# A change to a kernel

A Trainium2 kernel in raw Bass. Each change is traced through the code before it is run; then its result is given, and at the end why.

## The inputs

From the reference program:

~~~python
kernel_name = 'mk_decoder_preln_d2_seqx_r4_22b0cf'
~~~

The reference program's inputs, by name, type and shape:

~~~text
x: float32 [4, 1024, 256]
ctx_1024: float32 [4, 154, 256]
L0_attn_qkv_w: float32 [256, 768]
L0_attn_qkv_b: float32 [768]
L0_attn_w1_write: float32 [256, 64]
L0_attn_w2_write: float32 [256, 64]
L0_attn_w1_read: float32 [256, 64]
L0_attn_w2_read: float32 [256, 64]
L0_attn_kv_geo_w: float32 [256, 512]
L0_attn_out_w: float32 [256, 256]
L0_attn_out_b: float32 [256]
L0_attn_kv_gate: float32 []
L0_attn_mem_scale: float32 [16]
L0_attn_decay_logits: float32 [16]
L0_xattn_Wq: float32 [256, 256]
L0_xattn_bq: float32 [256]
L0_xattn_Wk: float32 [256, 256]
L0_xattn_bk: float32 [256]
L0_xattn_Wv: float32 [256, 256]
L0_xattn_bv: float32 [256]
L0_xattn_Wo: float32 [256, 256]
L0_xattn_bo: float32 [256]
L0_ffn_w1: float32 [1024, 256]
L0_ffn_conv_w: float32 [1024, 1, 3]
L0_ffn_conv_b: float32 [1024]
L0_ffn_w2: float32 [256, 1024]
L1_attn_w_in: float32 [768, 256]
L1_attn_b_in: float32 [768]
L1_attn_w_out: float32 [256, 256]
L1_attn_b_out: float32 [256]
L1_xattn_Wq: float32 [256, 256]
L1_xattn_bq: float32 [256]
L1_xattn_Wk: float32 [256, 256]
L1_xattn_bk: float32 [256]
L1_xattn_Wv: float32 [256, 256]
L1_xattn_bv: float32 [256]
L1_ffn_router_w: float32 [16, 256]
L1_ffn_router_bias: float32 [16]
L1_ffn_up_proj: float32 [16, 256, 128]
L1_ffn_gate_proj: float32 [16, 256, 128]
L1_ffn_down_proj: float32 [16, 128, 256]
L1_ffn_sh_gate: float32 [256, 256]
L1_ffn_sh_up: float32 [256, 256]
L1_ffn_sh_down: float32 [256, 256]
~~~

## The kernel

This version passes the check below. Parts that the changes do not touch are left out, as marked.

~~~python
import math
from contextlib import ExitStack, contextmanager
import numpy as np
import concourse.bass as bass
import concourse.mybir as mybir
F32 = mybir.dt.float32
BF16 = mybir.dt.bfloat16
U32 = mybir.dt.uint32
ALU = mybir.AluOpType
ACT = mybir.ActivationFunctionType
AX = mybir.AxisListType
P = 128
B, T, D, S = 4, 1024, 256, 154
NT = T // P
KD = D // P
H, DH = 16, 16
HG = 4
NG = H // HG
GW = HG * DH
HP = P // HG
HALF = 512
PARTS = 6
NR = PARTS * DH
NM = 3
HID = 1024
NH = HID // P
NE, ED = 16, 128
PAIRS = 21
CR = 7 * H
CTX = (128, S - 128)
FULL = (128,) * NT
ROUND = 12582912.0
LN_EPS = 1e-5
NEG = -1e30
J_SIGN = (1.0, -1.0, 1.0, 1.0, -1.0, 1.0)
class Token:
    def __init__(self, sem, count, loops):
        self.sem, self.count, self.loops = sem, count, loops
class Counts:
    def __init__(self, nc, per_trip):
        self.nc, self.per_trip = nc, per_trip
        self.count, self.loops, self.made, self.waited = {}, (), 0, {}
    def add(self, sem, n):
        self.count[sem] = self.count.get(sem, 0) + n
        return Token(sem, self.count[sem], self.loops)
    @contextmanager
    def loop(self, trips):
        number, self.made = self.made, self.made + 1
        before = dict(self.count)
        with self.nc.Fori(0, trips) as i:
            self.loops += ((i, number),)
            self.waited = {}
            yield i
            self.loops = self.loops[:-1]
        self.waited = {}
        each = {s: c - before.get(s, 0) for s, c in self.count.items() if c != before.get(s, 0)}
        each = {s.name: n for s, n in each.items()}
        self.per_trip[number] = each
        for s in self.count:
            self.count[s] = before.get(s, 0) + trips * each.get(s.name, 0)
    def wait(self, engine, who, token):
        assert self.loops[:len(token.loops)] == token.loops, "a token of a loop that has ended"
        key = (who, token.sem.name)
        if key in self.waited and self.waited[key] >= (len(token.loops), token.count):
            return
        self.waited[key] = (len(token.loops), token.count)
        value = token.count
        for i, number in token.loops:
            n = self.per_trip.get(number, {}).get(token.sem.name, 0)
            if n:
                value = i * n + value
        engine.wait_ge(token.sem, value)
        if value is not token.count:
            engine.sem_inc(self.carrier, 1)
    @contextmanager
    def fresh_loop(self, trips, engines):
        def restart():
            self.nc.all_engine_barrier()
            for e, sems in engines:
                for s in sems:
                    e.sem_clear(s)
            self.nc.all_engine_barrier()
            self.count, self.waited = {}, {}
            for e, sems in engines[:-1]:
                e.sem_inc(sems[0], 1)
                self.add(sems[0], 1)
# ... lines 87 to 90 left out
class Engine:
    def __init__(self, counts, engine, sem):
        self.counts, self.engine, self.sem = counts, engine, sem
        engine.sem_inc(sem, 1)
        counts.add(sem, 1)
    def after(self, *tokens):
        for t in tokens:
            if t is not None:
                self.counts.wait(self.engine, self.sem.name, t)
    def done(self, instruction):
        instruction.then_inc(self.sem, 1)
        return self.counts.add(self.sem, 1)
    def now(self):
        return self.counts.add(self.sem, 0)
    def own(self, instruction):
        t = self.done(instruction)
        self.after(t)
        return t
class Ring:
    def __init__(self, n, width=1, first=0):
        self.n, self.width, self.first, self.at, self.free = n, width, first, 0, [None] * n
    def take(self, engine):
        slot = self.at % self.n
        self.at += 1
        if self.free[slot] is not None:
            engine.after(self.free[slot])
        self.free[slot] = None
        return slot
    def release(self, slot, token):
        self.free[slot] = token
    def place(self, slot):
        return self.first + slot * self.width
class Area:
    def __init__(self, whole, words):
        self.whole, self.words, self.at = whole, words, 0
    def reset(self):
        self.at = 0
    def take(self, *shape, dtype=F32):
        n = math.prod(shape)
        words = n if dtype == F32 else n // 2
        assert self.at + words <= self.words, (self.at + words, self.words)
        v = self.whole[:, self.at:self.at + words]
        self.at += words
        if dtype != F32:
            v = v.bitcast(dtype)
        if len(shape) == 1:
            return v
        names = "abcde"[:len(shape)]
        sizes = dict(zip(names[1:], shape[1:]))
        return v.rearrange(f"p ({' '.join(names)}) -> p {' '.join(names)}", **sizes)
def spread(ap, axis, n):
    v = ap.unsqueeze(axis)
    shape = list(v.shape)
    shape[axis] = n
    return v.broadcast_to(shape)
def widen(ap, n):
    shape = list(ap.shape)
    shape[-1] = n
    return ap.broadcast_to(shape)
def build_program(nc, io, per_trip):
    c = Counts(nc, per_trip)
    ctx = ExitStack()
    with ctx:
        sem = lambda name: ctx.enter_context(nc.semaphore(name))
        sb = lambda name, *shape, dtype=F32: ctx.enter_context(nc.sbuf_tensor(name, [P, *shape], dtype))
        pe = Engine(c, nc.tensor, sem("pe_done"))
        act = Engine(c, nc.scalar, sem("act_done"))
        dve = Engine(c, nc.vector, sem("dve_done"))
# ... lines 159 to 161 left out
        sem_comb, sem_out = sem("combine_stored"), sem("out_stored")
        c.carrier = sem("register_waits")
        sp = nc.sync
        owned = [(e.engine, (e.sem,)) for e in (pe, act, dve, pool)] + \
            [(sp, (sem_x, sem_row, *sem_expert, sem_comb, sem_out))]
        def load(dst, src, s):
            sp.dma_start(dst, src).then_inc(s, 16)
            return c.add(s, 16)
        def sp_after(*tokens):
            for t in tokens:
                c.wait(sp, "sp", t)
        psum = ctx.enter_context(nc.psum_tensor("psum", [P, 8, HALF], F32))
        bank = lambda k: psum[:, k, :]
        banks = lambda k, n: psum[:, k:k + n, :]
        resident = {}
# ... lines 177 to 179 left out
        ident = resident["ident"]
        ident_bf = sb("ident_bf", P, dtype=BF16)
        ones = sb("ones", P)
        w1q = sb("w1q", KD, HID, dtype=BF16)
# ... lines 184 to 188 left out
        xn = sb("xn", NT, D)
        xT = sb("xT", KD, 1 + T)
        ctxT = sb("ctxT", KD, S)
        gate = sb("gate", NT, H)
        small = sb("small", 512)
        words = (nc.sbuf_bytes_remaining - 256) // 4
        area = Area(sb("work", words), words)
        def phase():
            nc.all_engine_barrier()
            area.reset()
        for name, t in resident.items():
            last = load(t[tuple(slice(None) for _ in t.shape)], io["r_" + name], sem_const)
        w1f = area.take(KD, HID)
        w2f = area.take(NH, D)
        load(w1f, io["w1T"], sem_const)
        last = load(w2f, io["w2T"], sem_const)
        dve.after(last)
        dve.done(nc.vector.tensor_copy(ident_bf[:, :], ident[:, :]))
        dve.own(nc.vector.memset(ones[:, :], 1.0))
        dve.done(nc.vector.memset(xT[:, :, 0:1], 0.0))
        for k, (w, wq) in enumerate(((w1f, w1q), (w2f, w2q))):
            flat = w.rearrange("p a b -> p (a b)")
            out = wq[:, :, :].rearrange("p a b -> p (a b)")
            summed = dve.done(nc.vector.tensor_reduce(small[:, k:k + 1], flat, AX.X, ALU.add,
                                                      apply_absolute_value=True))
            pe.after(summed)
            total = pe.done(nc.tensor.matmul(bank(k)[:, 0:1], ones[:, :], small[:, k:k + 1],
                                             start=True, stop=True))
            dve.after(total)
            mean = wscale[:, k:k + 1]
            dve.own(nc.vector.tensor_scalar(mean, bank(k)[:, 0:1], 1.0 / (D * HID), 1e-5,
                                            ALU.mult, ALU.max))
            dve.own(nc.vector.reciprocal(small[:, 2 + k:3 + k], mean))
            dve.own(nc.vector.tensor_scalar(flat, flat, small[:, 2 + k:3 + k], ROUND, ALU.mult, ALU.add))
            dve.own(nc.vector.tensor_scalar(flat, flat, ROUND, -1.0, ALU.subtract, ALU.max))
            dve.own(nc.vector.tensor_scalar(out, flat, 1.0, None, ALU.min))
        act.after(last)
        a = act.done(nc.scalar.activation(decay[0:CR, :], resident["logit_rows"][0:CR, :], ACT.Sigmoid))
        a = act.done(nc.scalar.activation(small[:, 16:32], resident["logits"][:, :], ACT.Sigmoid))
        dve.after(a)
        dve.own(nc.vector.tensor_tensor(mem_decay[:, :], small[:, 16:32], resident["mem_scale"][:, :], ALU.mult))
        def square_root(v, n, eps, at):
            s0, s1, s2 = (small[:, at + j * n:at + (j + 1) * n] for j in range(3))
            t = dve.own(nc.vector.tensor_scalar(s2, v, eps, None, ALU.add))
            act.after(t)
            t = act.done(nc.scalar.activation(s0, s2, ACT.Sqrt))
            dve.after(t)
            dve.own(nc.vector.tensor_scalar(s0, s0, 1e-18, None, ALU.max))
            dve.own(nc.vector.reciprocal(s1, s0))
            dve.own(nc.vector.tensor_tensor(s1, s1, s2, ALU.mult))
            dve.own(nc.vector.tensor_tensor(s0, s0, s1, ALU.add))
            dve.own(nc.vector.tensor_scalar(s0, s0, 0.5, None, ALU.mult))
            return s0
        def layer_norm():
            stats, mv = small[:, 128:128 + 6 * NT], small[:, 192:192 + 2 * NT]
            for i in range(NT):
                t = dve.done(nc.vector.bn_stats(stats[:, 6 * i:6 * i + 6], x[:, i, :]))
# ... lines 246 to 248 left out
            dve.after(t)
            mv2 = mv.rearrange("p (i two) -> p two i", two=2)
            root = square_root(mv2[:, 1, :], NT, LN_EPS, 256)
            rstd = small[:, 320:320 + NT]
            dve.own(nc.vector.reciprocal(rstd, root))
            return [dve.done(nc.vector.tensor_scalar(xn[:, i, :], x[:, i, :], mv[:, 2 * i:2 * i + 1],
                                                     rstd[:, i:i + 1], ALU.subtract, ALU.mult))
                    for i in range(NT)]
        def turn_xn(ready):
            for j in range(NT // 2):
                pe.after(ready[2 * j + 1])
                for a in range(2):
                    for k in range(KD):
                        ins = nc.tensor.transpose(bank(j)[:, (2 * a + k) * P:(2 * a + k + 1) * P],
                                                  xn[:, 2 * j + a, k * P:(k + 1) * P], ident[:, :])
                turned = pe.done(ins)
                act.after(turned)
                dst = xT[:, :, 1 + 2 * P * j:1 + 2 * P * (j + 1)].rearrange("p k (a c) -> p a k c", a=2)
                for a in range(2):
                    act.done(nc.scalar.copy(dst[:, a], bank(j)[:, 2 * a * P:2 * (a + 1) * P]
                                            .rearrange("p (k c) -> p k c", k=KD)))
        def norm_phase():
            turn_xn(layer_norm())
            phase()
        def x_tile(i, k):
            return xT[:, k, 1 + P * i:1 + P * (i + 1)]
        def ctx_tile(i, k):
            return ctxT[:, k, P * i:P * i + CTX[i]]
        def project(out, tile, rows, w, ready=None):
            for k in range(KD):
                ins = nc.tensor.matmul(out, tile(k), w[:, k, :], start=(k == 0), stop=(k == KD - 1))
            return pe.done(ins)
        def add_bias(dst, src, bias, token, ring, slot):
            dve.after(token)
            t = dve.done(nc.vector.tensor_tensor(dst, src, bias, ALU.add))
            ring.release(slot, t)
            return t
        def attention(q_all, k_all, v_all, keys, causal, oT):
            ns = len(keys)
            nk = sum(keys)
            first_rows, rows = NR, NR + NM
            parts = [area.take(NT * HG, PARTS, DH, dtype=BF16) for _ in range(2)]
            ahead = [area.take(HG, T, dtype=BF16) for _ in range(2)]
            qT, kT = (area.take(HG, T, dtype=BF16) for _ in range(2))
            V = area.take(ns, HG, HP)
            probs = area.take(4, 2, HALF)
            low = area.take(HALF)
            idle = xn[:, :, :].rearrange("p i d -> p (i d)").rearrange("p (four i d) -> p four i d", four=4, i=NT)
            tops = small[:, 0:2 * HG * NT].rearrange("p (h i two) -> p h i two", h=HG, two=2)
            top, top_rest = small[:, 64:96], small[:, 96:128]
            top_bf = small[:, 128:128 + 48].bitcast(BF16).rearrange("p (a b) -> p a b", b=NM)
            pool.own(nc.gpsimd.memset(kT[NR:rows, :, :], 1.0))
            pool.own(nc.gpsimd.memset(V, 1.0))
            dve.own(nc.vector.memset(small[:, 0:2 * HG * NT], -3e38))
            def split(e, g):
                eng, ops = (dve, nc.vector) if e == 0 else (pool, nc.gpsimd)
                src, n = ((q_all, NT), (k_all, ns))[e]
                flat, r = (idle[:, 2 * e + j, 0:n, :].rearrange("p i (h d) -> p (i h) d", d=DH) for j in range(2))
                part = parts[e][:, 0:n * HG]
                high, mid, last = ((0, 1, 2), (3, 4), 5) if e == 0 else ((0, 3, 5), (1, 4), 2)
                eng.own(ops.tensor_copy(idle[:, 2 * e, 0:n, :], src[:, :, bass.ds(g * GW, GW)]))
                copy = lambda at, v: eng.done(ops.tensor_copy(part[:, :, at, :], v))
                eng.after(copy(high[0], flat))
                eng.after(eng.done(ops.tensor_tensor(r, flat, part[:, :, high[0], :], ALU.subtract)))
                eng.after(copy(mid[0], r))
                eng.done(ops.tensor_tensor(part[:, :, last, :], r, part[:, :, mid[0], :], ALU.subtract))
                for at in high[1:]:
                    copy(at, part[:, :, high[0], :])
                return copy(mid[1], part[:, :, mid[0], :])
            def first_pass(made, copied):
                ring = Ring(2, first=4)
                turned, last = [], []
                def turn(e, h):
                    def piece():
                        sizes = FULL if e == 0 else keys
                        pe.after(made[e])
                        slot = ring.take(pe)
                        dst = bank(ring.place(slot)).bitcast(BF16)
                        for i, size in enumerate(sizes):
                            src = parts[e][0:size, i * HG + h].rearrange("p a b -> p (a b)")
                            ins = nc.tensor.transpose(dst[0:NR, i * P:i * P + size], src, ident_bf[0:size, 0:size])
                        act.after(pe.done(ins), *copied)
                        t = act.done(nc.scalar.copy(ahead[e][0:NR, h, 0:sum(sizes)], dst[0:NR, 0:sum(sizes)]))
                        ring.release(slot, t)
                        turned.append(t)
                    return piece
                def largest(i, h, part, s0, n, masked):
                    def piece():
                        slot = ring.take(pe)
                        pe.after(*turned)
                        dst = bank(ring.place(slot))[:, 0:n]
                        ins = nc.tensor.matmul(dst, ahead[0][0:NR, h, i * P:(i + 1) * P], ahead[1][0:NR, h, s0:s0 + n],
                                               start=True, stop=True)
                        dve.after(pe.done(ins))
                        out = tops[:, h, i, part:part + 1]
                        if masked:
                            w = n - masked
                            dve.own(nc.vector.tensor_tensor(dst[:, masked:n], dst[:, masked:n], resident["tri"][:, 0:w], ALU.add))
                        t = dve.done(nc.vector.tensor_reduce(out, dst, AX.X, ALU.max))
                        ring.release(slot, t)
                        last[:] = [t]
                    return piece
                def negate():
                    dve.after(*last)
                    dve.own(nc.vector.tensor_reduce(top, small[:, 0:2 * HG * NT].rearrange("p (a two) -> p a two", two=2),
                                                    AX.X, ALU.max, negate=True))
                    dve.own(nc.vector.tensor_copy(top_bf[:, :, 0], top))
                    dve.own(nc.vector.tensor_tensor(top_rest, top, top_bf[:, :, 0], ALU.subtract))
                    dve.own(nc.vector.tensor_copy(top_bf[:, :, 1], top_rest))
                    last[:] = [dve.done(nc.vector.tensor_tensor(top_bf[:, :, 2], top_rest, top_bf[:, :, 1], ALU.subtract))]
                def turn_top(h):
                    def piece():
                        pe.after(*last)
                        slot = ring.take(pe)
                        dst = bank(ring.place(slot)).bitcast(BF16)
                        for i in range(NT):
                            ins = nc.tensor.transpose(dst[NR:rows, i * P:(i + 1) * P], top_bf[:, h * NT + i, :], ident_bf[:, :])
                        act.after(pe.done(ins))
                        t = act.done(nc.scalar.copy(ahead[0][NR:rows, h, :], dst[NR:rows, 0:T]))
                        ring.release(slot, t)
                    return piece
                pieces = [turn(e, h) for h in range(HG) for e in (0, 1)]
                for h in range(HG):
                    for i in range(NT):
                        n = min(P * (i + 1), nk) if causal else nk
                        for part, s0 in enumerate(range(0, n, HALF)):
                            w = min(HALF, n - s0)
                            diag = causal and P * i < nk and s0 + w == n
                            if diag and P * i == s0:
                                pieces.append(masked_whole(i, h, part, s0, w, ring, turned, last))
                            else:
                                pieces.append(largest(i, h, part, s0, w, P * i - s0 if diag else 0))
                return pieces + [negate] + [turn_top(h) for h in range(HG)]
            def masked_whole(i, h, part, s0, n, ring, turned, last):
                def piece():
                    slot = ring.take(pe)
                    pe.after(*turned)
                    dst = bank(ring.place(slot))[:, 0:n]
                    ins = nc.tensor.matmul(dst, ahead[0][0:NR, h, i * P:(i + 1) * P], ahead[1][0:NR, h, s0:s0 + n],
                                           start=True, stop=True)
                    dve.after(pe.done(ins))
                    dve.own(nc.vector.tensor_tensor(dst, dst, resident["tri"][:, 0:n], ALU.add))
                    t = dve.done(nc.vector.tensor_reduce(tops[:, h, i, part:part + 1], dst, AX.X, ALU.max))
                    ring.release(slot, t)
                    last[:] = [t]
                return piece
            def group(g, more):
                late = dve.now()
                early = Token(late.sem, late.count - 3, late.loops)
                before = (pe.now(), act.now(), pool.now())
                dve.after(*before)
                for e, r in ((0, rows), (1, NR)):
                    copied = dve.done(nc.vector.tensor_copy((qT, kT)[e][0:r, :, :], ahead[e][0:r, :, :]))
                pool.after(*before, early)
                v_ready = pool.own(nc.gpsimd.tensor_copy(
                    V[:, :, :, 0:DH], v_all[:, :, bass.ds(g * GW, GW)].rearrange("p i (h d) -> p i h d", d=DH)))
                act.after(*before, early)
                pe.after(*before, copied)
                side = first_pass([split(e, g + 1) for e in range(2)], [copied]) if more else []
                acc_free = [late, late]
                scores, prob = Ring(2, 2), Ring(4)
                steps = [(half, s) for half in range(2) for s in range(ns) if not causal or P * s < HALF * (half + 1)]
                def score(half, s):
                    end = HALF * (half + 1)
                    t0 = max(HALF * half, P * s) if causal else HALF * half
                    n, size, out = end - t0, keys[s], []
                    for hp in range(2):
                        slot = scores.take(pe)
                        at = scores.place(slot)
                        for a in range(2):
                            h = 2 * hp + a
                            ins = nc.tensor.matmul(bank(at + a)[0:size, 0:n], kT[0:rows, h, P * s:P * s + size],
                                                   qT[0:rows, h, t0:end], start=True, stop=True)
                        t = pe.done(ins)
                        ps = prob.take(act)
                        act.after(t)
                        t = act.done(nc.scalar.activation(probs[0:size, ps, :, 0:n], banks(at, 2)[0:size, :, 0:n],
                                                          ACT.Exp, scale=DH ** -0.5))
                        scores.release(slot, t)
                        if causal and t0 == P * s:
                            pool.after(t)
                            w = min(P, n)
                            blk = probs[0:size, ps, :, 0:w]
                            t = pool.done(nc.gpsimd.affine_select(
                                out=blk, in_=blk, pattern=[[0, 2], [1, w]], compare_op=ALU.is_ge,
                                fill=0.0, base=0, channel_multiplier=-1))
                        out.append((ps, t))
                    return t0 - HALF * half, n, size, out
                def values(half, s, t0, n, size, out):
                    last = steps[-1] == (half, s) or steps[steps.index((half, s)) + 1][0] != half
                    pe.after(*(t for _, t in out), v_ready)
                    if s == 0:
                        pe.after(acc_free[half])
                    for h in range(HG):
                        ps = out[h // 2][0]
                        ins = nc.tensor.matmul(bank(6 + half)[HP * h:HP * (h + 1), t0:t0 + n], V[0:size, s, h, :],
                                               probs[0:size, ps, h % 2, 0:n], start=(s == 0), stop=last,
                                               skip_group_check=True)
                    t = pe.done(ins)
                    for ps, _ in out:
                        prob.release(ps, t)
                    if last:
                        acc = bank(6 + half)
                        dve.after(t, dve.now())
                        dve.own(nc.vector.stream_shuffle(low, acc, [DH] * 32))
                        dve.own(nc.vector.reciprocal(low, low))
                        dst = oT[:, bass.ds(g, 1), HALF * half:HALF * (half + 1)].rearrange("p a t -> p (a t)")
                        acc_free[half] = dve.done(nc.vector.tensor_tensor(dst, acc, low, ALU.mult))
                waiting, done = score(*steps[0]), 0
                for j, step in enumerate(steps):
                    following = score(*steps[j + 1]) if j + 1 < len(steps) else None
                    upto = len(side) * (j + 1) // len(steps)
                    for piece in side[done:upto]:
                        piece()
                    done = upto
                    values(*step, *waiting)
                    waiting = following
            made = [split(e, 0) for e in range(2)]
            for piece in first_pass(made, []):
                piece()
            with c.loop(NG - 1) as g:
                group(g, True)
            group(NG - 1, False)
            phase()
        def out_project(oT, w, bias):
            ring = Ring(8)
            for i in range(NT):
                slot = ring.take(pe)
                for g in range(NG):
                    ins = nc.tensor.matmul(bank(slot)[:, 0:D], oT[:, g, P * i:P * (i + 1)], w[:, g, :],
                                           start=(g == 0), stop=(g == NG - 1))
                dve.after(pe.done(ins))
                dve.own(nc.vector.tensor_tensor(x[:, i, :], x[:, i, :], bank(slot)[:, 0:D], ALU.add))
                t = dve.done(nc.vector.tensor_tensor(x[:, i, :], x[:, i, :], bias[:, :], ALU.add))
                ring.release(slot, t)
            phase()
        def geometry():
            lines = area.take(NT, 2 * 2 * 4 * H)
            for i in range(NT):
                for k in range(KD):
                    nc.tensor.matmul(bank(i)[:, 0:64], xT[:, k, P * i:P * (i + 1)], resident["geo"][:, k, 0:64],
                                     start=(k == 0), stop=(k == KD - 1))
                for k in range(KD):
                    ins = nc.tensor.matmul(bank(i)[:, 64:256], x_tile(i, k), resident["geo"][:, k, 64:256],
                                           start=(k == 0), stop=(k == KD - 1))
                t = pe.done(ins)
                act.after(t)
                copied = act.done(nc.scalar.copy(lines[:, i, :], bank(i)[:, 0:256]))
            dve.after(copied)
            pts = lines.rearrange("p i (w r) -> p (i w) r", w=2).rearrange("p n (two c h) -> p n two c h", two=2, c=4)
            one, two = pts[:, :, 0], pts[:, :, 1]
            L, N, LN = (area.take(2 * NT, 6, H) for _ in range(3))
            for i, (k0, n) in enumerate(((0, 3), (3, 2), (5, 1))):
                dve.done(nc.vector.tensor_tensor(L[:, :, k0:k0 + n, :], spread(one[:, :, i, :], 2, n),
                                                 two[:, :, i + 1:4, :], ALU.mult))
                t = dve.done(nc.vector.tensor_tensor(N[:, :, k0:k0 + n, :], one[:, :, i + 1:4, :],
                                                     spread(two[:, :, i, :], 2, n), ALU.mult))
            dve.after(t)
            flat = lambda v: v.rearrange("p a b c -> p (a b c)")
            dve.own(nc.vector.tensor_tensor(flat(L), flat(L), flat(N), ALU.subtract))
            dve.own(nc.vector.tensor_tensor(flat(N), flat(L), flat(L), ALU.mult))
            n2, s0, s1, rn = (area.take(2 * NT * H) for _ in range(4))
            dve.own(nc.vector.tensor_reduce(n2.rearrange("p (a h) -> p a h", h=H), N.rearrange("p a k h -> p a h k"),
                                            AX.X, ALU.add))
            act.after(dve.now())
            dve.after(act.done(nc.scalar.activation(s0, n2, ACT.Sqrt)))
            dve.own(nc.vector.tensor_scalar(s0, s0, 1e-18, None, ALU.max))
            dve.own(nc.vector.reciprocal(s1, s0))
            dve.own(nc.vector.tensor_tensor(s1, s1, n2, ALU.mult))
            dve.own(nc.vector.tensor_tensor(s0, s0, s1, ALU.add))
            dve.own(nc.vector.tensor_scalar(s0, s0, 0.5, 1e-12, ALU.mult, ALU.max))
            dve.own(nc.vector.reciprocal(rn, s0))
            by = lambda v, w: v.rearrange("p (i w) k h -> p i w k h", w=2)[:, :, w]
            rnv = rn.rearrange("p (i w h) -> p i w h", w=2, h=H)
            for k in range(6):
# ... lines 524 to 530 left out
            for p in range(6):
                n = 6 - p
                t = dve.done(nc.vector.tensor_tensor(prods[:, :, s:s + n, :], spread(LN[:, :, p, :], 2, n),
                                                     LN[:, :, p:6, :], ALU.mult))
                s += n
            pe.after(t)
            turned = area.take(2, 3, T)
            ring = Ring(4, 2)
            flat_prods = prods.rearrange("p a s h -> p a (s h)")
            got = {}
            for w in range(2):
                for q in range(3):
                    slot = ring.take(pe)
                    dst = banks(ring.place(slot), 2).rearrange("p a b -> p (a b)")
                    for i in range(NT):
                        ins = nc.tensor.transpose(dst[0:CR, P * i:P * (i + 1)],
                                                  flat_prods[:, 2 * i + w, q * CR:(q + 1) * CR], ident[:, :])
                    act.after(pe.done(ins))
                    got[w, q] = act.done(nc.scalar.copy(turned[0:CR, w, q, :], dst[0:CR, :]))
                    ring.release(slot, got[w, q])
            state = area.take(3, 1 + T)
            dve.done(nc.vector.memset(state[:, :, 0:1], 0.0))
            for q in range(3):
                dve.after(got[0, q])
                t = dve.done(nc.vector.tensor_tensor_scan(state[0:CR, q, 1:1 + T], widen(decay[0:CR, :], T),
                                                          turned[0:CR, 0, q, :], 0.0, ALU.mult, ALU.add))
            dve.after(t, got[1, 2])
            read = turned[0:CR, 1]
            t = dve.done(nc.vector.tensor_tensor(read, read, state[0:CR, :, 0:T], ALU.mult))
            pe.after(t, act.now())
            for i in range(NT):
                for q in range(3):
                    ins = nc.tensor.matmul(bank(0)[:, H * i:H * (i + 1)], turned[0:CR, 1, q, P * i:P * (i + 1)],
                                           resident["pair_sum"][0:CR, q, :], start=(q == 0), stop=(q == 2))
            dve.after(pe.done(ins))
            t = dve.own(nc.vector.tensor_tensor(gate[:, :, :], bank(0)[:, 0:H * NT].rearrange("p (i h) -> p i h", h=H),
                                                spread(mem_decay[:, :], 1, NT), ALU.mult))
            act.after(t)
            dve.after(act.done(nc.scalar.activation(gate[:, :, :], gate[:, :, :], ACT.Sigmoid)))
            dve.done(nc.vector.tensor_scalar(gate[:, :, :], gate[:, :, :], resident["kv_gate"][:, 0:1], None, ALU.mult))
            phase()
        def column_to_rows(columns, dst):
            diag = area.take(NT, P)
            for i in range(NT):
                t = dve.done(nc.vector.tensor_scalar(diag[:, i, :], ident[:, :], columns[:, i:i + 1], None, ALU.mult))
            pe.after(t)
            for i in range(NT):
                ins = nc.tensor.matmul(banks(6, 2).rearrange("p a b -> p (a b)")[:, P * i:P * (i + 1)], ones[:, :],
                                       diag[:, i, :], start=True, stop=True)
            t = pe.done(ins)
            act.after(t)
            return act.done(nc.scalar.copy(dst, banks(6, 2).rearrange("p a b -> p (a b)")))
        def quantiser(top, inverse, scale, w_inverse):
            dve.own(nc.vector.tensor_scalar(top, top, 1e-5, None, ALU.max))
            dve.own(nc.vector.reciprocal(scale, top))
            dve.own(nc.vector.tensor_scalar(scale, scale, 127.0, None, ALU.mult))
            dve.own(nc.vector.tensor_scalar(inverse, top, 1.0 / 127.0, w_inverse, ALU.mult, ALU.mult))
# ... lines 588 to 668 left out
        def wide_attention():
# ... lines 670 to 696 left out
            E = area.take(2, S)
            ET = area.take(2, 2, P)
# ... lines 699 to 728 left out
        def experts(b):
# ... lines 730 to 774 left out
            turn = [0]
            def expert(wg, wu, wd, weight, ready, first=False, last=False):
                made = []
                for half in range(2):
# ... lines 779 to 836 left out
        with c.fresh_loop(B, owned) as b:
# ... lines 838 to 893 left out
            for i, n in enumerate(CTX):
# ... lines 895 to 897 left out
                dve.after(add_bias(kv[0:n, i, D:2 * D], bank(slot)[0:n, D:2 * D], resident["cross_kvb"][0:n, D:2 * D], t, ring, slot))
            def rotate(dst, src, i, n):
                even = lambda v, o: v.rearrange("p (h f two) -> p two h f", f=8, two=2)[:, o]
                xe, xo = even(src[0:n, i, :], 0), even(src[0:n, i, :], 1)
                cos = spread(resident["cos"][0:n, i, :], 1, H)
                sin = spread(resident["sin"][0:n, i, :], 1, H)
                a1, a2 = t1[0:n, 0:H, :], t2[0:n, 0:H, :]
                for o, (u, v, op) in enumerate(((cos, sin, ALU.subtract), (sin, cos, ALU.add))):
                    dve.done(nc.vector.tensor_tensor(a1, xe, u, ALU.mult))
                    dve.own(nc.vector.tensor_tensor(a2, xo, v, ALU.mult))
                    dve.own(nc.vector.tensor_tensor(even(dst, o), a1, a2, op))
# ... lines 909 to 935 left out
def tiles(w):
    return np.ascontiguousarray(w.reshape(w.shape[0] // P, P, -1).transpose(1, 0, 2))
def rows(v, n=P):
    return np.ascontiguousarray(np.tile(v.reshape(1, -1), (n, 1)))
def head_rows(w):
    n = w.shape[1]
    out = np.zeros((HG, HP, NG, n), np.float32)
    out[:, :DH] = w.reshape(NG, HG, DH, n).transpose(1, 2, 0, 3)
    return out.reshape(P, NG, n)
# ... lines 945 to 948 left out
    slot = 0
# ... lines 950 to 954 left out
    tri = np.where(np.arange(P)[None, :] <= np.arange(P)[:, None], 0.0, NEG).astype(np.float32)
# ... lines 956 to 958 left out
def kernel(**i):
# ... lines 960 to 966 left out
    resident = {
# ... lines 968 to 972 left out
        "logit_rows": np.ascontiguousarray(np.tile(logit, P // H).reshape(P, 1)),
# ... lines 974 to 993 left out
    def write(per_trip):
        nc = bacc.Bacc("TRN2", target_bir_lowering=False, num_devices=1)
        io = {k: nc.dram_tensor("in_" + k, v.shape, F32, kind="ExternalInput").ap() for k, v in arrays.items()}
        io["combine"] = nc.dram_tensor("combine", (NE, T), F32, kind="Internal").ap()
        io["out"] = nc.dram_tensor("out", (B, T, D), F32, kind="ExternalOutput").ap()
        build_program(nc, io, per_trip)
        return nc
# ... lines 1001 to 1005 left out
~~~

## The check

Each version is built for the chip and then run in the instruction-level simulator with its race detector on. The run must end, and the outputs must be finite and agree with the reference within bounds. A version can fail by a data race, a semaphore race, a deadlock, NaN or inf, wrong values, a read of memory that it has not written, or a refusal by the build. The simulator fills memory that was never written with NaN and refuses most reads of bytes that still belong to an earlier tile.

## Change 1, to the kernel above

~~~diff
--- before.py
+++ after.py
@@ -292,7 +292,7 @@
             qT, kT = (area.take(HG, T, dtype=BF16) for _ in range(2))
             V = area.take(ns, HG, HP)
             probs = area.take(4, 2, HALF)
-            low = area.take(HALF)
+            low, low_turned = area.take(HALF), xT[:, 1, 1:1 + HALF]
             idle = xn[:, :, :].rearrange("p i d -> p (i d)").rearrange("p (four i d) -> p four i d", four=4, i=NT)
             tops = small[:, 0:2 * HG * NT].rearrange("p (h i two) -> p h i two", h=HG, two=2)
             top, top_rest = small[:, 64:96], small[:, 96:128]
@@ -301,7 +301,8 @@
             pool.own(nc.gpsimd.memset(V, 1.0))
             dve.own(nc.vector.memset(small[:, 0:2 * HG * NT], -3e38))
             def split(e, g):
-                eng, ops = (dve, nc.vector) if e == 0 else (pool, nc.gpsimd)
+                eng, ops = (dve, nc.vector) if e == 0 or causal else (pool, nc.gpsimd)
+                eng.after(eng.now(), pe.now())
                 src, n = ((q_all, NT), (k_all, ns))[e]
                 flat, r = (idle[:, 2 * e + j, 0:n, :].rearrange("p i (h d) -> p (i h) d", d=DH) for j in range(2))
                 part = parts[e][:, 0:n * HG]
@@ -315,86 +316,66 @@
                 for at in high[1:]:
                     copy(at, part[:, :, high[0], :])
                 return copy(mid[1], part[:, :, mid[0], :])
-            def first_pass(made, copied):
+            def first_pass(made, copied, following):
                 ring = Ring(2, first=4)
-                turned, last = [], []
+                turned, last = [], {}
                 def turn(e, h):
-                    def piece():
-                        sizes = FULL if e == 0 else keys
-                        pe.after(made[e])
-                        slot = ring.take(pe)
-                        dst = bank(ring.place(slot)).bitcast(BF16)
-                        for i, size in enumerate(sizes):
-                            src = parts[e][0:size, i * HG + h].rearrange("p a b -> p (a b)")
-                            ins = nc.tensor.transpose(dst[0:NR, i * P:i * P + size], src, ident_bf[0:size, 0:size])
-                        act.after(pe.done(ins), *copied)
-                        t = act.done(nc.scalar.copy(ahead[e][0:NR, h, 0:sum(sizes)], dst[0:NR, 0:sum(sizes)]))
-                        ring.release(slot, t)
-                        turned.append(t)
-                    return piece
-                def largest(i, h, part, s0, n, masked):
-                    def piece():
-                        slot = ring.take(pe)
-                        pe.after(*turned)
-                        dst = bank(ring.place(slot))[:, 0:n]
-                        ins = nc.tensor.matmul(dst, ahead[0][0:NR, h, i * P:(i + 1) * P], ahead[1][0:NR, h, s0:s0 + n],
-                                               start=True, stop=True)
-                        dve.after(pe.done(ins))
-                        out = tops[:, h, i, part:part + 1]
-                        if masked:
-                            w = n - masked
-                            dve.own(nc.vector.tensor_tensor(dst[:, masked:n], dst[:, masked:n], resident["tri"][:, 0:w], ALU.add))
-                        t = dve.done(nc.vector.tensor_reduce(out, dst, AX.X, ALU.max))
-                        ring.release(slot, t)
-                        last[:] = [t]
-                    return piece
-                def negate():
-                    dve.after(*last)
-                    dve.own(nc.vector.tensor_reduce(top, small[:, 0:2 * HG * NT].rearrange("p (a two) -> p a two", two=2),
-                                                    AX.X, ALU.max, negate=True))
-                    dve.own(nc.vector.tensor_copy(top_bf[:, :, 0], top))
-                    dve.own(nc.vector.tensor_tensor(top_rest, top, top_bf[:, :, 0], ALU.subtract))
-                    dve.own(nc.vector.tensor_copy(top_bf[:, :, 1], top_rest))
-                    last[:] = [dve.done(nc.vector.tensor_tensor(top_bf[:, :, 2], top_rest, top_bf[:, :, 1], ALU.subtract))]
-                def turn_top(h):
-                    def piece():
-                        pe.after(*last)
-                        slot = ring.take(pe)
-                        dst = bank(ring.place(slot)).bitcast(BF16)
-                        for i in range(NT):
-                            ins = nc.tensor.transpose(dst[NR:rows, i * P:(i + 1) * P], top_bf[:, h * NT + i, :], ident_bf[:, :])
-                        act.after(pe.done(ins))
-                        t = act.done(nc.scalar.copy(ahead[0][NR:rows, h, :], dst[NR:rows, 0:T]))
-                        ring.release(slot, t)
-                    return piece
-                pieces = [turn(e, h) for h in range(HG) for e in (0, 1)]
-                for h in range(HG):
-                    for i in range(NT):
-                        n = min(P * (i + 1), nk) if causal else nk
-                        for part, s0 in enumerate(range(0, n, HALF)):
-                            w = min(HALF, n - s0)
-                            diag = causal and P * i < nk and s0 + w == n
-                            if diag and P * i == s0:
-                                pieces.append(masked_whole(i, h, part, s0, w, ring, turned, last))
-                            else:
-                                pieces.append(largest(i, h, part, s0, w, P * i - s0 if diag else 0))
-                return pieces + [negate] + [turn_top(h) for h in range(HG)]
-            def masked_whole(i, h, part, s0, n, ring, turned, last):
-                def piece():
+                    sizes = FULL if e == 0 else keys
+                    pe.after(made[e])
+                    slot = ring.take(pe)
+                    dst = bank(ring.place(slot)).bitcast(BF16)
+                    for i, size in enumerate(sizes):
+                        src = parts[e][0:size, i * HG + h].rearrange("p a b -> p (a b)")
+                        ins = nc.tensor.transpose(dst[0:NR, i * P:i * P + size], src, ident_bf[0:size, 0:size])
+                    act.after(pe.done(ins), *copied)
+                    t = act.done(nc.scalar.copy(ahead[e][0:NR, h, 0:sum(sizes)], dst[0:NR, 0:sum(sizes)]))
+                    ring.release(slot, t)
+                    turned.append(t)
+                def split_following():
+                    for e in range(2):
+                        split(e, following)
+                def largest(h, i, part, s0, n):
                     slot = ring.take(pe)
                     pe.after(*turned)
                     dst = bank(ring.place(slot))[:, 0:n]
                     ins = nc.tensor.matmul(dst, ahead[0][0:NR, h, i * P:(i + 1) * P], ahead[1][0:NR, h, s0:s0 + n],
                                            start=True, stop=True)
                     dve.after(pe.done(ins))
-                    dve.own(nc.vector.tensor_tensor(dst, dst, resident["tri"][:, 0:n], ALU.add))
+                    if causal and P * i < nk and s0 <= P * i < s0 + n:
+                        diag = dst[:, P * i - s0:n]
+                        dve.own(nc.vector.tensor_tensor(diag, diag, resident["tri"][:, 0:s0 + n - P * i], ALU.add))
                     t = dve.done(nc.vector.tensor_reduce(tops[:, h, i, part:part + 1], dst, AX.X, ALU.max))
                     ring.release(slot, t)
-                    last[:] = [t]
-                return piece
+                    last[h] = t
+                def negate(h):
+                    dve.after(last[h])
+                    at = slice(h * NT, (h + 1) * NT)
+                    dve.own(nc.vector.tensor_reduce(top[:, at], tops[:, h], AX.X, ALU.max, negate=True))
+                    dve.own(nc.vector.tensor_copy(top_bf[:, at, 0], top[:, at]))
+                    dve.own(nc.vector.tensor_tensor(top_rest[:, at], top[:, at], top_bf[:, at, 0], ALU.subtract))
+                    dve.own(nc.vector.tensor_copy(top_bf[:, at, 1], top_rest[:, at]))
+                    last[h] = dve.done(nc.vector.tensor_tensor(top_bf[:, at, 2], top_rest[:, at], top_bf[:, at, 1], ALU.subtract))
+                def turn_top(h):
+                    pe.after(last[h])
+                    slot = ring.take(pe)
+                    dst = bank(ring.place(slot)).bitcast(BF16)
+                    for i in range(NT):
+                        ins = nc.tensor.transpose(dst[NR:rows, i * P:(i + 1) * P], top_bf[:, h * NT + i, :], ident_bf[:, :])
+                    act.after(pe.done(ins))
+                    ring.release(slot, act.done(nc.scalar.copy(ahead[0][NR:rows, h, :], dst[NR:rows, 0:T])))
+                pieces = [(turn, e, h) for h in range(HG) for e in (0, 1)] + [(split_following,)] * (following is not None)
+                for h in range(HG):
+                    units = []
+                    for i in range(NT):
+                        n = min(P * (i + 1), nk) if causal else nk
+                        units += [(largest, h, i, part, s0, min(HALF, n - s0)) for part, s0 in enumerate(range(0, n, HALF))]
+                    if h:
+                        units.insert(2, (turn_top, h - 1))
+                    pieces += units + [(negate, h)]
+                return pieces + [(turn_top, HG - 1)]
             def group(g, more):
                 late = dve.now()
-                early = Token(late.sem, late.count - 3, late.loops)
+                early = Token(late.sem, late.count - 4, late.loops)
                 before = (pe.now(), act.now(), pool.now())
                 dve.after(*before)
                 for e, r in ((0, rows), (1, NR)):
@@ -404,11 +385,11 @@
                     V[:, :, :, 0:DH], v_all[:, :, bass.ds(g * GW, GW)].rearrange("p i (h d) -> p i h d", d=DH)))
                 act.after(*before, early)
                 pe.after(*before, copied)
-                side = first_pass([split(e, g + 1) for e in range(2)], [copied]) if more else []
+                side = first_pass([None, None], [copied], (g + 2) % NG) if more else []
                 acc_free = [late, late]
                 scores, prob = Ring(2, 2), Ring(4)
                 steps = [(half, s) for half in range(2) for s in range(ns) if not causal or P * s < HALF * (half + 1)]
-                def score(half, s):
+                def score(half, s, between):
                     end = HALF * (half + 1)
                     t0 = max(HALF * half, P * s) if causal else HALF * half
                     n, size, out = end - t0, keys[s], []
@@ -433,6 +414,7 @@
                                 out=blk, in_=blk, pattern=[[0, 2], [1, w]], compare_op=ALU.is_ge,
                                 fill=0.0, base=0, channel_multiplier=-1))
                         out.append((ps, t))
+                        between()
                     return t0 - HALF * half, n, size, out
                 def values(half, s, t0, n, size, out):
                     last = steps[-1] == (half, s) or steps[steps.index((half, s)) + 1][0] != half
@@ -450,22 +432,33 @@
                     if last:
                         acc = bank(6 + half)
                         dve.after(t, dve.now())
-                        dve.own(nc.vector.stream_shuffle(low, acc, [DH] * 32))
-                        dve.own(nc.vector.reciprocal(low, low))
+                        dve.own(nc.vector.transpose(low_turned, acc))
+                        sums = low_turned.rearrange("p (n c) -> p n c", c=32)[:, :, DH]
+                        inverse = small[:, 192:192 + HALF // 32]
+                        dve.own(nc.vector.reciprocal(inverse, sums))
+                        dve.own(nc.vector.transpose(low.rearrange("p (n c) -> p n c", c=32), spread(inverse, 2, 32)))
                         dst = oT[:, bass.ds(g, 1), HALF * half:HALF * (half + 1)].rearrange("p a t -> p (a t)")
                         acc_free[half] = dve.done(nc.vector.tensor_tensor(dst, acc, low, ALU.mult))
-                waiting, done = score(*steps[0]), 0
+                places = 4 * len(steps) - 2
+                run = [0, 0]
+                def some_side():
+                    run[0] += 1
+                    upto = min(len(side), -(-len(side) * run[0] // places))
+                    for piece, *args in side[run[1]:upto]:
+                        piece(*args)
+                    run[1] = upto
+                waiting = score(*steps[0], lambda: None)
                 for j, step in enumerate(steps):
-                    following = score(*steps[j + 1]) if j + 1 < len(steps) else None
-                    upto = len(side) * (j + 1) // len(steps)
-                    for piece in side[done:upto]:
-                        piece()
-                    done = upto
+                    if j + 1 < len(steps):
+                        following = score(*steps[j + 1], some_side)
+                    some_side()
                     values(*step, *waiting)
+                    some_side()
                     waiting = following
+                assert run[1] == len(side)
             made = [split(e, 0) for e in range(2)]
-            for piece in first_pass(made, []):
-                piece()
+            for piece, *args in first_pass(made, [], 1):
+                piece(*args)
             with c.loop(NG - 1) as g:
                 group(g, True)
             group(NG - 1, False)
~~~

### Trace

1. The diff, hunk by hunk.
 - `low_turned` is added as an alias of `xT[:, 1, 1:1 + HALF]`.
 - `split` runs e=1 on `dve` when causal, and first waits for its own engine and for PE. It touches `parts` and `idle` (in `xn`).
 - `first_pass` becomes tuples of callables. `masked_whole` folds into `largest`; `negate` and `turn_top` work per head (`tops`, `top`, `top_rest`, `top_bf`, banks 4 and 5); `split_following` joins the pieces.
 - `early` becomes `late.count - 4`.
 - In `group`, the side pass gets `[None, None]` and `(g + 2) % NG`.
 - `score` gains `between()`.
 - `values` replaces the shuffle by two transposes and a reciprocal on 16 columns, in `small[:, 192:208]`.
 - The scheduler of side pieces is rewritten around `places`, and the pre-loop call passes `following` 1.

2. `low_turned`. Does it destroy live data? `xT` is [P, 2, 1025]; the slice is k=1, columns 1 to 512, so the zero column 0 stays. Attention reads `q_all`, `k_all`, `v_all`, not `xT`. `turn_xn` rewrites columns 1 to 1024 at each `norm_phase`. `geometry` reads `xT`; its call is left out. Its `gate` is token-major [P, NT, H], while attention's output `oT` has tokens along the free axis, which fits a gate applied before attention, though no printed line decides it. Earlier PE reads of `xT` are ordered: the first write follows `dve.after(t, dve.now())`, with t a later PE count, and the Trainium skill states that matmuls complete in program order.

3. The arithmetic in `values`. `acc` holds for head h, at partitions 32h to 32h+31, sixteen values and then sixteen copies of the sum, since V's columns 16 to 31 stay 1.0. The VectorE transpose works on 32×32 blocks, as the Trainium skill says. So `low_turned[32h+r, 32n+c] = acc[32h+c, 32n+r]`. Column c = DH = 16 gives the sum for token 32n+r, shape [128, 16].
 The reciprocal goes to `inverse`. The second transpose reads `spread(inverse, 2, 32)`, shape [128, 16, 32], step 0 inside. It gives `low[32h+r, 32n+c] = inverse[32h+c, n]`, the reciprocal for token 32n+c on every row r, which the multiply needs. Both APs have the same 3-D shape and fp32 type. One operand is in PSUM, the rest in SBUF, legal for VectorE.

4. Ordering inside that chain. Each of the first three operations is `own`, so each result is waited for. The multiply reads `low` with only `done`; the next half begins with `dve.now()`, closing the write over `low`. `small[:, 192:208]` lies past `top_bf`, which ends at 176, and the layer norm's `mv` there is dead. All of `acc` is written: s=0 covers every column of the half on all four 32-partition strips.

5. `early`. The last four VectorE counts before `late` should be harmless to skip. Does a side piece follow the final `values`? Causal with `FULL` keys: 12 steps, places = 46; calls are 11·4 + 2 = 46. Pieces: 8 turns, 1 split, 4·(12+1) units and negates, 3 inserted turn_tops, 1 final: 65. Place 45 ends at ceil(63.59) = 64, so the last place runs only piece 64, `turn_top(3)`, PE and ACT. `negate(3)`, piece 63, falls before `values`. So the skipped four are exactly the transpose chain and multiply, on `low_turned`, `inverse`, `low`, `oT` and bank 7.
 `CTX` keys: 4 steps, places = 14, pieces 8+1+36+3+1 = 49. Place 13 ends at 46, so pieces 46 to 48 follow `values`: one reduce, five negate operations, then `turn_top(3)`. `early` then leaves out the last four of the negate, on `top`, `top_rest` and `top_bf`, and covers the values chain: a stronger wait. Pool writes V and ACT writes `probs`; neither is touched by a skipped operation. Trip 0 skips the pre-loop negate's tail, equally harmless. PE gets `copied`, later than `late`.

6. Which group is in `parts`? Pre-loop: split 0, turn 0, `split_following` writes 1. Trip 0 turns 1 and splits 2. Trip 1 turns 2 and splits 3. Trip 2 turns 3 and splits (4 % 4) = 0, unused. `group(3, False)` has no pieces: `upto` = 0 and the assert holds. Slices reach at most 192+64 = 256. The modulo is on a loop value; Bass expressions are lowered to register operations, and no printed line shows `%` on one, a small build risk.

7. With `made` None, who orders PE's transposes after the earlier split? `pe.after(*before, copied)`: `copied` follows all earlier VectorE work, and `before` contains `pool.now()` for the non-causal e=1. Turns come later on PE. The reverse, split over `parts` still being read: `eng.after(eng.now(), pe.now())` is issued after the eighth turn's `pe.done`, so every transpose is complete. `eng.now()` covers `idle` and the previous split's unfinished copies. In the causal case e=0 uses quarters 0 and 1 of `idle`, e=1 quarters 2 and 3, so the two on one engine do not meet.

8. `largest` and the mask. Causal i=0: s0=0, n=128, diag columns 0:128 with `tri[:, 0:128]`. i=5: part 0 is 0:512, unmasked since 640 is outside; part 1 is s0=512, n=256, diag 128:256, width 512+256−640 = 128. i=7: diag 384:512. These match the replaced conditions. The unused second entry for i<4 holds −3e38 from the memset.

9. `negate(h)` reduces `tops[:, h]`, [P, 8, 2], to `top[:, 8h:8h+8]`; `last[h]` is the final reduce of that head, waited for. `turn_top(h)` reads `top_bf` rows 8h to 8h+7 after the negate's last token. It is inserted at index 2 of head h+1, after `negate(h)` in trace order, so `last[h]` is already the new token. Next trip's writes of `top_bf` follow `dve.after(*before)`, which includes PE's reads.

10. `ahead`. ACT's copies over `ahead` wait for `copied`, so the move to `qT` and `kT` has finished. `largest` waits on all eight `turned` tokens, since all turns precede it. Next trip's move waits for `act.now()`, including `turn_top(3)`'s copy of partitions 96 to 98.

11. Banks and deadlock. Scores use 0 to 3, side 4 and 5, accumulators 6 and 7. The side ring of two is released by ACT or VectorE inside each piece, so its next `take` waits on an earlier-issued operation. A new ring starts with free slots; `before` and `copied` cover the old readers. `prob` has four slots: `score(j+1)` retakes those of j−1, released in `values(j-1)`, already traced. Every wait names a token issued earlier in one common trace order, so no cycle forms, also with pieces between the two hp halves. `acc_free` guards banks 6 and 7 at s=0.

12. Weighing. No fault is found. The riskiest new accesses are the transpose into `xT`, closed by `dve.after(t, dve.now())` and the rewriting by `turn_xn`, with a left-out caller as the residual doubt, and the split over `parts`, closed by `eng.after(eng.now(), pe.now())`. The modulo on a register and the step-0 transpose are minor build risks. A pass is forecast.

Verdict before the run: it passes the check (chance of passing: 80 in 100).

### Result

The version passed the check.

## Why change 1 passed

A near version failed with a data race:

~~~text
RaceCondition: Single-core race (core 0)
WRITE(small) without proper synchronization with prior op READ(small) which is PE instruction #551, but this WRITE is only synchronized with PE instructions through #550.
Prior Instruction I-2821 :  PE Matmult out=[dt.bfloat16@psum_set+791552:[[8192, 3], [1, 128]]] in=[dt.bfloat16@ident_bf_set:[[128, 128], [1, 128]], dt.bfloat16@small_set+328:[[1024, 128], [1, 3]]] start_tensor_calc=True stop_tensor_calc=True is_transpose=True tile_size=(128, 32) tile_position=(0, 96) 
Current Instruction I-2800 : DVE Reciprocal out=[dt.float32@small_set+160:[[512, 128], [1, 16]]] in=[dt.float32@xT_set+1042:[[2050, 128], [32, 16]]]  update:S[dve_done]++1
~~~

From that version to this one:

~~~diff
--- before.py
+++ after.py
@@ -435,5 +435,5 @@
                         dve.own(nc.vector.transpose(low_turned, acc))
                         sums = low_turned.rearrange("p (n c) -> p n c", c=32)[:, :, DH]
-                        inverse = small[:, 160:160 + HALF // 32]
+                        inverse = small[:, 192:192 + HALF // 32]
                         dve.own(nc.vector.reciprocal(inverse, sums))
                         dve.own(nc.vector.transpose(low.rearrange("p (n c) -> p n c", c=32), spread(inverse, 2, 32)))
~~~

The riskiest spot is where `inverse` sits in `small`. `top_bf` is `small[:, 128:128 + 48]`, ending at word 176. In a looped causal group with `FULL` keys there are 65 side pieces and 46 places. Place 45 runs through piece 63, counted from 0, so `negate(3)` (piece 63) runs before the last `values`, while `turn_top(3)` is issued after it. `turn_top` waits for `last[h]`, the token of `negate(3)`, not for the reciprocal, and the reciprocal does not wait for those transposes.

`inverse = small[:, 192:192 + HALF // 32]` occupies 192 to 207, so no ordering with them is needed.

The near version put it at 160 to 175. Its message names a PE transpose reading `small_set+328` in bf16: 328 = 256 + 3·24, row 24 of `top_bf`, head 3, i = 0, in words 164 and 165. The DVE Reciprocal writes `small_set+160`, 16 words, synchronized only through PE #550. Row 24 fits `turn_top(3)`; that it belongs to a causal group's last `values` is likely, since the message names no group.

The deciding rule comes from the message and the code: a write over bytes another engine reads needs an ordering wait, or separate bytes. Here separate bytes do it.

On a chip. No chip run of this version is shown, and a pass in the simulator leaves that open.

The trace in hindsight. The forecast was right. Step 4 decided it: `small[:, 192:208]` "lies past `top_bf`, which ends at 176". Step 5 holds the other half, that with `FULL` keys only `turn_top(3)` follows the last causal `values`, but the two were never joined, and step 12 ranked other accesses as riskiest. The result settles in the simulator the doubts over `%` on the loop value, the step-0 transpose input and the reuse of `xT`; the last rested in step 2 on left-out callers.

To carry over. When a change places a new scratch slice in a shared buffer and also moves side work around it, list the word ranges still to be read by pieces issued later on another engine, and check that the slice misses them or that a wait orders the two.
